# A change to a kernel

A Trainium2 kernel in Tile. Each change is traced through the code before it is run; then its result is given, and at the end why.

## The inputs

From the reference program:

~~~python
kernel_name = 'mk_gnn_resnorm_d4_gnn_r16_8f65f5'
~~~

The reference program's inputs, by name, type and shape:

~~~text
x: float32 [6250, 256]
src: int32 [106250]
dst: int32 [106250]
edge_type_16: int32 [106250]
edge_type_32: int32 [106250]
edge_weight1: float32 [106250, 1]
L0_gnn_W_l: float32 [256, 256]
L0_gnn_b_l: float32 [256]
L0_gnn_W_r: float32 [256, 256]
L0_gnn_gamma: float32 [256]
L0_gnn_beta: float32 [256]
L1_gnn_relvectors: float32 [16, 256]
L1_gnn_w_ih: float32 [768, 256]
L1_gnn_w_hh: float32 [768, 256]
L1_gnn_b_ih: float32 [768]
L1_gnn_b_hh: float32 [768]
L2_gnn_bases: float32 [8, 256, 256]
L2_gnn_w_comp: float32 [32, 8]
L3_gnn_W_qkv: float32 [256, 768]
L3_gnn_W_o: float32 [256, 256]
L3_gnn_ln1_g: float32 [256]
L3_gnn_ln1_b: float32 [256]
L3_gnn_W_i: float32 [256, 1024]
L3_gnn_W_out2: float32 [1024, 256]
L3_gnn_ln2_g: float32 [256]
L3_gnn_ln2_b: float32 [256]
~~~

## The kernel

This version passes the check below. Parts that the changes do not touch are left out, as marked.

~~~python
from contextlib import ExitStack
import numpy as np
import concourse.bass as bass
import concourse.tile as tile
from concourse import mybir
from concourse._compat import with_exitstack
F32 = mybir.dt.float32
F32R = mybir.dt.float32r
BF16 = mybir.dt.bfloat16
I32 = mybir.dt.int32
AF = mybir.ActivationFunctionType
ALU = mybir.AluOpType
# ... lines 13 to 16 left out
PSUM = bass.MemoryType.PSUM
DRAM = bass.MemoryType.DRAM
N, D, E = 6250, 256, 106250
NP = N + 128
K = 16
LB = 43
STEP = 128 * K - LB
G = -(-E // STEP)
# ... lines 25 to 29 left out
WD = WQ + LB + 128
NBAD = 10
# ... lines 32 to 34 left out
    return bass.AP(tensor=ap.tensor, offset=ap.offset, ap=[[0, p]] + [list(s) for s in ap.ap[1:]])
class _Gnn:
    def __init__(self, ctx, tc, a):
        self.ctx, self.tc, self.nc, self.a = ctx, tc, tc.nc, a
    def setup(self):
        nc, a = self.nc, self.a
        cp = self.cp = self.ctx.enter_context(self.tc.tile_pool(name="const", bufs=1))
        dp = self.ctx.enter_context(self.tc.tile_pool(name="dram", bufs=1, space=DRAM))
# ... lines 43 to 45 left out
        self.xq = dp.tile([NP, 4 * D], F32, name="xq")
        self.lanes = dp.tile([G, 4, 128], F32, name="lanes")
        self.pick = dp.tile([G * 4, 128, 2, 4, 128], BF16, name="pick")
# ... lines 49 to 57 left out
        self.slot = ep.tile([128, G, K], I32, name="slot")
# ... lines 59 to 67 left out
        self.ident = cp.tile([128, 128], F32, name="ident")
# ... lines 69 to 72 left out
        raw = cp.tile([128, G + 1], F32, name="raw")
# ... lines 74 to 80 left out
        with self.tc.tile_pool(name="setup", bufs=1) as sp:
# ... lines 82 to 86 left out
        self.w1 = xs.enter_context(self.tc.tile_pool(name="w1", bufs=1))
# ... lines 88 to 125 left out
        st = pool.tile([128, 6], F32, name="st")[0:n]
        nc.vector.bn_stats(st, y)
        mv = pool.tile([128, 2], F32, name="mv")[0:n]
# ... lines 129 to 142 left out
    def layer0(self, background):
# ... lines 144 to 146 left out
        with ExitStack() as ctx:
# ... lines 148 to 179 left out
                        S = sp.tile([128, 128], F32, name="S")
# ... lines 181 to 193 left out
                            pv = ps.tile([128, 2], F32, name="po")
                        S = sp.tile([128, 128], F32, name="S")
# ... lines 196 to 208 left out
                pt = ps.tile([128, 2, 128], F32, name="pt")
# ... lines 210 to 213 left out
                po = ps.tile([128, D], F32, name="po")
# ... lines 215 to 227 left out
                on = wk.tile([128, D], F32, name="on", bufs=2)
                nc.scalar.activation(on, ob, AF.Copy, scale=ss)
                pu = ps.tile([128, 2, 128], F32, name="pt")
# ... lines 231 to 244 left out
            with tc.tile_pool(name="ownp", bufs=1) as op:
# ... lines 246 to 255 left out
            A, B = (self.w1.tile([128, 2], F32, name=n) for n in "AB")
# ... lines 257 to 275 left out
        pt = ps.tile([128, 2, 128], F32, name="pt")[0:G, 0]
# ... lines 277 to 280 left out
    def close_up(self, pp):
# ... lines 282 to 284 left out
        with self.tc.tile_pool(name="close", bufs=1, side="right") as sp:
            for t in range(2):
                n = 4 * min(GB, G - GB * t)
                tile_ = lambda name, dt=I32, w=WD: sp.tile([4 * GB, w], dt, name=name)[0:n]
                def load(name, dt=I32, w=WD + 2):
                    v = tile_(name, dt, w)
                    nc.sync.dma_start(v, a[name][t, 0:n])
                    return v
# ... lines 293 to 306 left out
                sh, n1, m, P = tile_("sh"), tile_("n1", F32, WD + 1), tile_("m"), tile_("P")
# ... lines 308 to 325 left out
                W, A = src[:, 0:WD].bitcast(F32), sh
# ... lines 327 to 340 left out
                P = P[:, 0:WQ]
                def turned(out, v, add=None):
                    pt = pp.tile([128, 4, 128], F32, name="pt")[:, :, 0:n]
# ... lines 344 to 384 left out
        mv = pool.tile([128, 2, 2], F32, name="mvb")
# ... lines 386 to 397 left out
    def activate(self):
        nc, tc, a = self.nc, self.tc, self.a
        A, B = self.AB
# ... lines 401 to 404 left out
        with ExitStack() as ctx:
            pool = lambda n, b, **k: ctx.enter_context(tc.tile_pool(name=n, bufs=b, **k))
            wk, sm, ps = pool("l0k2", 3, reuse_waits="tile"), pool("l0m2", 6), pool("l0p2", 4, space=PSUM)
            ctx.enter_context(tc.manual_schedule(engines=ORDERED))
            xs, rT, pt, mv, hl, yn = self.residuals, {}, {}, {}, {}, {}
            def relu(q):
                rT[q] = wk.tile([128, 2, B3, 128], F32, name="rT")
                for h in range(2):
                    nc.scalar.activation(rT[q][:, h, 0:size(q)], outT[:, q * B3:q * B3 + size(q), h], AF.Relu,
                                         bias=B[:, h:h + 1], scale=A[:, h:h + 1])
# ... lines 415 to 421 left out
            def stats(q):
                mv[q] = sm.tile([128, B3, 2], F32, name="mvs")
                st = sm.tile([128, B3, 6], F32, name="st")
# ... lines 425 to 428 left out
            def root(q):
                nc.scalar.activation(mv[q][:, 0:size(q), 1], mv[q][:, 0:size(q), 1], AF.Sqrt, bias=self.eps(1e-5))
            def shift(q):
                n = size(q)
                nc.vector.reciprocal(mv[q][:, 0:n, 1], mv[q][:, 0:n, 1])
                nc.vector.scalar_tensor_tensor(mv[q][:, 0:n, 0], mv[q][:, 0:n, 0], -1.0, mv[q][:, 0:n, 1], ALU.mult, ALU.mult)
            def norm(q):
                n = size(q)
                nc.scalar.activation(yn[q][:, 0], pt[q][0][:, 0], AF.Identity,
                                     bias=mv[q][:, 0, 0:1], scale=mv[q][:, 0, 1:2])
# ... lines 439 to 443 left out
            def high(q):
                n = size(q)
                hl[q] = wk.tile([128, B3, 2, D], F32R, name="hl")
# ... lines 447 to 459 left out
    def weights1(self, ps):
        nc, tc, a = self.nc, self.tc, self.a
        wp = self.w1
# ... lines 463 to 469 left out
        with tc.tile_pool(name="l1b", bufs=1) as sp:
# ... lines 471 to 477 left out
            for c in range(3):
                pr = ps.tile([128, D], F32, name="po")[0:16]
# ... lines 480 to 488 left out
    def layer1(self):
        nc, tc, a = self.nc, self.tc, self.a
        load = self.weights2()
        with ExitStack() as ctx:
            pool = lambda n, b, **k: ctx.enter_context(tc.tile_pool(name=n, bufs=b, **k))
            wp, ps = pool("l1w", 1), pool("l1p", 1, space=PSUM)
# ... lines 495 to 501 left out
            sp, wk, sm, gp = pool("l1s", 24), pool("l1k", 2), pool("l1m", 4), pool("l1g", 20)
            ctx.enter_context(tc.manual_schedule(engines=ORDERED))
            chunks = [(g, j) for g in range(G) for j in range(OWN)]
            AHEAD = 10
            o, ready = {}, {}
            def fetch(g, j):
# ... lines 508 to 513 left out
                S = sp.tile([128, 128], F32R, name="S")
# ... lines 515 to 518 left out
            def add(g, j):
# ... lines 520 to 522 left out
                t, S, Sb = ready.pop((g, j))
# ... lines 524 to 531 left out
            def rows(g):
                nr = self.node0(g)
                hl = hls[g] = wk.tile([128, 2, D], F32, name="hl", bufs=3)
# ... lines 535 to 540 left out
            def gru(g):
# ... lines 542 to 550 left out
                pt = ps.tile([128, 4, 128], F32, name="pt")
# ... lines 552 to 589 left out
                st = sm.tile([128, 6], F32, name="st6")
                nc.vector.bn_stats(st, y)
                mv = sm.tile([128, 2], F32, name="mv")
# ... lines 593 to 602 left out
            load = load(wk)
# ... lines 604 to 620 left out
    def weights2(self):
        nc, tc, a = self.nc, self.tc, self.a
        st = self.stack2 = ExitStack()
        wp = st.enter_context(tc.tile_pool(name="w2", bufs=1, side="right"))
# ... lines 625 to 629 left out
        def load(pool):
            for b in range(8):
                self.split(pool, bases[:, :, b], a["bases"][b].rearrange("(h p) o -> p h o", p=128))
                yield
            for c in range(0, 3 * D, D):
                self.split(pool, Wqkv[:, :, :, c:c + D], a["Wqkv"].rearrange("(h p) o -> p h o", p=128)[:, :, c:c + D])
                yield
            nc.sync.dma_start(b2, _bc(a["ln2"][1:2]))
            wc = pool.tile([96, 8], F32, name="wc")
            for i in range(3):
                nc.sync.dma_start(wc[32 * i:32 * i + 32], a["wcomp"])
            for i in range(3):
                part = slice(32 * i, 32 * i + 32)
                nc.vector.tensor_copy(wc3[part], wc[part])
                for _ in range(i):
                    nc.vector.tensor_tensor(wc[part], wc[part], wc3[part], ALU.subtract)
                    nc.vector.tensor_copy(wc3[part], wc[part])
            yield
        return load
    def split(self, pool, out, src):
        nc = self.nc
        raw = pool.tile([128, 2, D], F32, name="raw", bufs=1)
        nc.sync.dma_start(raw, src)
        nc.scalar.copy(out[:, 0], raw)
        nc.vector.tensor_tensor(out[:, 1], raw, out[:, 0].bitcast(F32), ALU.subtract)
    def windows(self, pp):
# ... lines 656 to 658 left out
        with self.tc.tile_pool(name="winp", bufs=1) as sp:
# ... lines 660 to 663 left out
                pt = pp.tile([128, 4, 128], F32, name="pt").rearrange("p a b -> p (a b)")[:, 0:(g1 - g0) * K]
# ... lines 665 to 670 left out
    def slots(self, pp):
        nc = self.nc
        with self.tc.tile_pool(name="slotp", bufs=1, side="right") as sp:
# ... lines 674 to 677 left out
            ps = [pp.tile([128, 4, 128], F32, name="pt").rearrange("p a b -> p (a b)")[:, 0:n] for _ in range(2)]
# ... lines 679 to 693 left out
    def layer2(self):
        nc, tc, a = self.nc, self.tc, self.a
        load = self.weights3()
        with ExitStack() as ctx:
            pool = lambda n, b, **k: ctx.enter_context(tc.tile_pool(name=n, bufs=b, **k))
            wp, wk, sm = pool("l2w", 1), pool("l2k", 2), pool("l2m", 4)
            gp = pool("l2g", 13)
# ... lines 701 to 713 left out
            def at(step, rank, f, *args):
                plan.setdefault(step, []).append((rank, f, args))
            class Group:
# ... lines 717 to 816 left out
                def combine(o, q):
                    if q == 0:
                        o.po = ps.tile([128, D], F32, name="po")
# ... lines 820 to 822 left out
                def stats(o, i):
                    if i == 0:
                        o.y = wk.tile([128, D], F32, name="y")
                        nc.vector.scalar_tensor_tensor(o.y, o.po, 0.0, o.x, ALU.max, ALU.add)
                        o.st = sm.tile([128, 6], F32, name="st")
                        nc.vector.bn_stats(o.st, o.y)
                    elif i == 1:
                        o.mv = sm.tile([128, 2], F32, name="mv")
# ... lines 831 to 833 left out
                def norm(o):
# ... lines 835 to 837 left out
                    o.xq = wk.tile([128, 4, D], F32, name="xq")
                    nc.scalar.activation(o.xq[:, 0], o.y, AF.Identity, bias=mv[:, 0:1], scale=mv[:, 1:2])
                def turn(o):
                    o.pt = ps.tile([128, 2, 128], F32, name="pt")
# ... lines 842 to 854 left out
                def query(o, i):
                    if i == 0:
                        o.pq = ps.tile([128, D], F32, name="pt")
# ... lines 858 to 871 left out
            small = [(h, i, j) for i, j in ((0, 0), (0, 1), (1, 0)) for h in range(2)]
            groups = [Group(g) for g in range(G)]
            for i in range(8):
                at(OWN * (4 + i) + 11, 9, next, load, None)
# ... lines 876 to 878 left out
    def sort(self):
        nc, tc, a = self.nc, self.tc, self.a
        W = NSORT // 128
        with ExitStack() as ctx:
            pp = ctx.enter_context(tc.tile_pool(name="sortp", bufs=2, space=PSUM))
# ... lines 884 to 888 left out
            sp = ctx.enter_context(tc.tile_pool(name="sort", bufs=1, side="right"))
# ... lines 890 to 895 left out
            pi = sp.tile([128, 1], I32, name="pi")
            nc.gpsimd.iota(pi, pattern=[[0, 1]], base=0, channel_multiplier=1)
            bit = sp.tile([128, 7], I32, name="bit")
            for m in range(7):
                nc.vector.tensor_scalar(bit[:, m:m + 1], pi, m, 1, ALU.logical_shift_right, ALU.bitwise_and)
# ... lines 901 to 916 left out
            def transpose():
                for q in range(W // 512):
                    pt = pp.tile([128, 4, 128], F32, name="pt")
                    for i in range(4):
                        nc.tensor.transpose(pt[:, i], buf[cur][:, (4 * q + i) * 128:(4 * q + i + 1) * 128], self.ident)
                    nc.scalar.copy(buf[1 - cur][:, q * 512:(q + 1) * 512], pt.rearrange("p a b -> p (a b)"))
            for k in range(1, 18):
# ... lines 924 to 926 left out
                elif k < 10:
# ... lines 928 to 930 left out
                elif k == 10:
# ... lines 932 to 962 left out
    def by_source(self, buf, pp):
# ... lines 964 to 971 left out
        at = lambda off, ap: bass.AP(tensor=keys.tensor, offset=keys.offset + off, ap=ap)
        with tc.tile_pool(name="bysrc", bufs=1) as sp:
# ... lines 974 to 976 left out
            nk = sp.tile([128, G], I32, name="nk")
            nc.sync.dma_start(nk, at(LB, [[0, 128], [STEP, G]]))
# ... lines 979 to 986 left out
            nc.vector.tensor_scalar(nk, nk, 13, 0x1FFF, ALU.logical_shift_right, ALU.bitwise_and)
            n3 = self.n3 = cp.tile([128, G + 1], F32, name="n3")
            nc.vector.tensor_copy(n3[:, 0:G], nk)
# ... lines 990 to 993 left out
            nc.vector.tensor_tensor(rel, ef, n3[:, 0:G, None].to_broadcast([128, G, K]), ALU.subtract)
# ... lines 995 to 1004 left out
            for i, j in ((0, 0), (1, K - 1)):
                col = sp.tile([128, G], F32, name=f"col{i}")
                nc.vector.tensor_copy(col, rel[:, :, j])
                pt = pp.tile([128, 4, 128], F32, name="pt")[0:G, 0]
                nc.tensor.transpose(pt, col, self.ident)
                nc.scalar.copy(ft[:, i], pt)
# ... lines 1011 to 1027 left out
    def pickers(self, g, ps, wk):
        nc = self.nc
        sts = []
        for q in range(6):
            for i in range(4):
                c = 4 * q + i
                if c < K:
                    if i == 0:
                        sts.append(wk.tile([128, 2, 4, 128], BF16, name="st", bufs=6))
# ... lines 1037 to 1040 left out
            if q > 1:
                st, n4 = sts[q - 2], min(4, K - 4 * (q - 2))
                pS = ps.tile([128, 4, 128], BF16, name="pS")
                for i in range(n4):
                    nc.tensor.transpose(pS[:, i], st[:, 0, i], self.identb)
                nc.scalar.copy(st[:, 1, 0:n4], pS[:, 0:n4])
                nc.sync.dma_start(self.pick[g * 4 + q - 2][:, :, 0:n4], st[:, :, 0:n4])
            yield
    def weights3(self):
        nc, tc, a = self.nc, self.tc, self.a
        self.stack3 = ExitStack()
        wp = self.stack3.enter_context(tc.tile_pool(name="l3w", bufs=1))
        def load():
            Wo = wp.tile([128, 2, D], F32, name="Wo")
            nc.sync.dma_start(Wo, a["Wo"].rearrange("(h p) o -> p h o", p=128))
            ln1 = wp.tile([128, 2, 2], F32, name="ln1")
            nc.sync.dma_start(ln1, a["ln1"])
# ... lines 1058 to 1067 stand in the diff
                yield
            steps, carry = [], []
            for i in range(2):
                steps.append(wp.tile([128, 8 * K + 1], F32, name=f"steps{i}"))
# ... lines 1072 to 1091 stand in the diff
            ctx.enter_context(tc.manual_schedule(engines=ORDERED | {mybir.EngineType.Pool}))
            plan = {}
            def at(step, rank, f, *args):
# ... lines 1095 to 1101 stand in the diff
                        at(s + j * 4 // 5 + 33, 3, o.add, j)
                    for q in range(NQ):
# ... lines 1104 to 1110 stand in the diff
                        at(s + p, 2, o.query, p)
                        at(s + p + 2, 3, o.multiply, p)
                    at(s + 14, 6, o.limits)
                    at(s + 19, 1, o.scan)
                    at(s + 21, 1, o.up)
                    at(s + 23, 1, o.across)
                    at(s + 25, 6, o.back)
# ... lines 1118 to 1122 left out
                    at(s + 52, 4, o.project)
                    left = G - 1 - g
                    e = s + K * left
                    last = lambda n, *v: e + v[left] if left < len(v) else s + n
                    at(last(54, 53), 0, o.residual)
                    st = last(56, 53)
                    for i in range(2):
# ... lines 1130 to 1159 stand in the diff
                        o.row = nc.values_load(self_.n3i[0:1, g:g + 1], engines=SP, min_val=0, max_val=N,
                                               skip_runtime_bounds_check_because=CHECKED)
                        Q = wk.tile([128, 2, D], F32, name="Q", bufs=2)
                        nc.sync.dma_start(Q.rearrange("p h d -> p (h d)"), self_.xq[bass.ds(o.row, 128), 2 * D:])
                        o.Q = Q.bitcast(F32R)
                        o.s = wk.tile([128, 8, K], F32, name="s", bufs=3)
                    if j % 4 == 0:
# ... lines 1167 to 1176 stand in the diff
                    for j in range(p, min(p + 2, K)):
                        for h in range(2):
                            nc.tensor.matmul(pq[:, j - p], o.ST[j // 4][:, j % 4], o.Q[:, h], start=h == 0, stop=h == 1)
                def multiply(o, p):
                    q, n = p // 4, min(2, K - p)
                    if p % 4 == 0:
                        o.pr[q] = wk.tile([128, 4, D], F32, name="pr")
                    i = p % 4
                    nc.vector.tensor_tensor(o.pr[q][:, i:i + n], o.pq.pop(p)[:, 0:n], o.t[q][:, i:i + n, 0], ALU.mult)
                def reduce(o, q):
                    n = size(q)
                    nc.vector.tensor_reduce(o.s[:, :, 4 * q:4 * q + n].rearrange("p h j -> p j h"),
                                            o.pr.pop(q)[:, 0:n].rearrange("p j (h d) -> p j h d", h=8), AX.X, ALU.add)
                def limits(o):
                    o.ln = wk.tile([8, 4, 128], F32, name="ln")
                    src = self_.lanes[o.g]
                    nc.sync.dma_start(o.ln, bass.AP(tensor=src.tensor, offset=src.offset, ap=[[0, 8], [128, 4], [1, 128]]))
                    nc.scalar.copy(steps[o.g % 2][:, 0:8 * K].rearrange("p (h j) -> p h j", h=8),
                                   self_.step[:, o.g, None, :].to_broadcast([128, 8, K]))
                def scan(o):
                    st, s = steps[o.g % 2], o.s
                    m1 = wk.tile([128, 8, K], F32, name="m1", bufs=1)
                    nc.vector.tensor_tensor_scan(flat(m1), st[:, 0:8 * K], flat(s), -BIG, ALU.add, ALU.max)
                    m = o.m = wk.tile([128, 8, K], F32, name="m")
                    nc.vector.tensor_tensor_scan(flat(m)[:, ::-1], st[:, 1:][:, ::-1], flat(m1)[:, ::-1], -BIG, ALU.add, ALU.max)
                def up(o):
                    pl = o.pl = ps.tile([128, 512], F32, name="pl")
                    nc.tensor.transpose(pl[0:8, 0:128], o.m[:, :, K - 1], self_.ident)
                    nc.tensor.transpose(pl[0:8, 128:256], o.m[:, :, 0], self_.ident)
                def across(o):
                    up = o.pl[0:8, 0:256].rearrange("p (i n) -> p i n", i=2)
                    ca, ln = carry[o.g % 2], o.ln
                    nc.vector.tensor_tensor(ca[:, 0, 1:128], up[:, 0, 0:127], ln[:, 0, 1:128], ALU.add)
                    nc.vector.tensor_tensor(ca[:, 1, 0:127], up[:, 1, 1:128], ln[:, 1, 0:127], ALU.add)
                    co = o.co = wk.tile([8, 2, 128], F32, name="co", bufs=1)
                    nc.vector.tensor_tensor_scan(co[:, 0], ln[:, 2], ca[:, 0], -BIG, ALU.add, ALU.max)
                    nc.vector.tensor_tensor_scan(co[:, 1][:, ::-1], ln[:, 3][:, ::-1], ca[:, 1][:, ::-1], -BIG, ALU.add, ALU.max)
                def back(o):
                    for i in range(2):
                        nc.tensor.transpose(o.pl[:, 256 + 8 * i:264 + 8 * i], o.co[:, i], self_.ident[0:8, 0:8])
                def weigh(o):
# ... lines 1218 to 1223 left out
                        nc.vector.tensor_tensor(m, m, mm[:, i], ALU.max)
                    nc.vector.tensor_tensor(s, s, m, ALU.subtract)
                def exp(o):
                    nc.scalar.activation(o.s, o.s, AF.Exp, scale=1.0 / 32.0 ** 0.5)
                    o.weights(0)
                def weights(o, q):
                    n = size(q)
# ... lines 1231 to 1240 stand in the diff
                    if q:
                        o.weights(q)
                    vw = o.vw[q]
                    w = o.s[:, :, 4 * q:4 * q + n].rearrange("p h j -> p j h")
                    e = nc.gpsimd if q == NQ - 1 else nc.vector
                    e.tensor_tensor(vw[:, 0:n, 0:D].rearrange("p j (h d) -> p j h d", h=8),
                                            o.t[q][:, 0:n, 1].rearrange("p j (h d) -> p j h d", h=8),
                                            w[:, :, :, None].to_broadcast([128, n, 8, 32]), ALU.mult)
                def add(o, j):
                    if j == 0:
                        o.pa = ps.tile([128, D + 8], F32, name="pa")
                    nc.tensor.matmul(o.pa, o.S[j // 4][:, j % 4], o.vw[j // 4][:, j % 4], start=j == 0, stop=j == K - 1)
                def divide(o, i):
                    if i == 0:
                        o.x = nk.tile([128, D], F32, name="x")
                        nc.sync.dma_start(o.x, self_.xq[bass.ds(o.row, 128), 0:D])
                        o.dn = sm.tile([128, 8], F32, name="dn")
                        nc.vector.tensor_scalar(o.dn, o.pa[:, D:], 1e-30, None, ALU.max)
                    elif i == 1:
                        nc.vector.reciprocal(o.dn, o.dn)
                    else:
                        o.att = nk.tile([128, D], F32, name="att")
                        nc.vector.tensor_tensor(heads(o.att), heads(o.pa[:, 0:D]), o.dn[:, :, None].to_broadcast([128, 8, 32]), ALU.mult)
                def turn_att(o):
                    pt = ps.tile([128, 2, 128], F32, name="pt")
                    for h in range(2):
                        nc.tensor.transpose(pt[:, h], o.att[:, h * 128:(h + 1) * 128], self_.ident)
                    o.T = nk.tile([128, 2, 128], F32, name="T")
                    nc.scalar.copy(o.T, pt)
                def project(o):
                    o.po = ps.tile([128, D], F32, name="pt")
                    for h in range(2):
                        nc.tensor.matmul(o.po, o.T[:, h], Wo[:, h], start=h == 0, stop=h == 1)
                def residual(o):
                    o.y = nk.tile([128, D], F32, name="y")
                    nc.vector.tensor_tensor(o.y, o.po, o.x, ALU.add)
                def stats(o, i):
                    if i == 0:
                        o.six = sm.tile([128, 6], F32, name="st6")
                        nc.vector.bn_stats(o.six, o.y)
                    else:
                        o.mv = sm.tile([128, 2], F32, name="mv", bufs=8)
                        nc.vector.bn_aggr(o.mv, o.six)
# ... lines 1284 to 1322 stand in the diff
                        nc.vector.scalar_tensor_tensor(v, v, mv[:, 0:1], g2, ALU.subtract, ALU.mult)
                    elif i == 1:
                        nc.vector.reciprocal(mv[:, 1:2], mv[:, 1:2])
                    else:
                        nc.vector.scalar_tensor_tensor(v, v, mv[:, 1:2], o.x, ALU.mult, ALU.add)
                def shift(o, i):
                    if i == 0:
                        return nc.vector.reciprocal(o.mv[:, 1:2], o.mv[:, 1:2])
                    nc.vector.scalar_tensor_tensor(o.mv[:, 0:1], o.mv[:, 0:1], -1.0, o.mv[:, 1:2], ALU.mult, ALU.mult)
# ... lines 1332 to 1337 stand in the diff
                for _, f, args in sorted(plan[step], key=lambda e: e[0]):
                    f(*args)
    def note(self, col, v, op=ALU.max):
        self.nc.vector.tensor_reduce(self.bad[0:v.shape[0], col:col + 1], v, AX.XY if len(v.shape) == 3 else AX.X, ALU.max)
    def check_destinations(self):
        nc, tc = self.nc, self.tc
        W = NSORT // 128
        with tc.tile_pool(name="chk", bufs=1) as sp:
# ... lines 1346 to 1351 left out
            nc.vector.tensor_tensor(t, d[:, 1:], d[:, 0:W], ALU.subtract)
# ... lines 1353 to 1367 left out
    def check_sources(self):
        nc, tc = self.nc, self.tc
        with tc.tile_pool(name="chk3", bufs=1) as sp:
            c = sp.tile([128, G], F32, name="c")
            nc.vector.tensor_tensor(c, self.n3[:, 1:], self.n3[:, 0:G], ALU.subtract)
# ... lines 1373 to 1377 left out
    def verdict(self):
        nc, tc = self.nc, self.tc
        with tc.tile_pool(name="ver", bufs=1) as sp, tc.tile_pool(name="verp", bufs=1, space=PSUM) as pp:
# ... lines 1381 to 1385 left out
            pr = pp.tile([1, NBAD], F32, name="pr")
            nc.tensor.transpose(pr, col, self.ident[0:NBAD, 0:NBAD])
            one = sp.tile([1, 1], F32, name="one")
            nc.vector.tensor_reduce(one, pr, AX.X, ALU.add)
# ... lines 1390 to 1392 left out
    def general(self):
# ... lines 1394 to 1399 left out
        with ExitStack() as ctx:
            pool = lambda n, b, **k: ctx.enter_context(tc.tile_pool(name=n, bufs=b, **k))
            wp, wk, ps = pool("gw", 1), pool("gk", 1), pool("gp", 1, space=PSUM)
# ... lines 1403 to 1408 left out
            idb = wp.tile([128, 128], F32, name="low")
            nc.vector.tensor_tensor(idb, self.iof, self.iop, ALU.is_lt)
            def load(name, src, shape, **k):
                t = wp.tile(shape, F32, name=name)
                nc.sync.dma_start(t, src)
                return t
            def fill(acc, v):
                w = acc.shape[1]
                z = wp.tile([128, w], F32, name=f"fill{w}")
                nc.vector.memset(z, v)
                with tc.For_i(0, TR, 128) as i:
                    nc.sync.dma_start(acc[bass.ds(i, 128), :], z)
            def chunk(i, key):
                e = wk.tile([128, 4], I32, name="e")
                nc.sync.dma_start(e, a["edges"][bass.ds(i, 128), :])
# ... lines 1424 to 1427 left out
                pt = ps.tile([128, 128], F32, name="pt")
                nc.tensor.transpose(pt, kb, self.ident)
                M = wk.tile([128, 128], F32, name="M")
# ... lines 1431 to 1435 left out
                nc.vector.tensor_tensor(r[:, 1:2], r[:, 1:2], kf, ALU.subtract)
                nc.vector.tensor_tensor(r[:, 1:2], r[:, 1:2], r[:, 0:1], ALU.mult)
                nc.vector.tensor_tensor(r[:, 1:2], r[:, 1:2], kf, ALU.add)
                row = wk.tile([128, 1], I32, name="row")
                nc.vector.tensor_copy(row, r[:, 1:2])
                return e, M, row
# ... lines 1442 to 1445 left out
            def combine(acc, row, M, v, op=ALU.add):
                w = v.shape[1]
                t = fetch(f"r{w}", acc, row, w)
# ... lines 1449 to 1455 left out
                put(acc, row, t)
            def put(acc, row, t):
                nc.gpsimd.indirect_dma_start(out=acc, out_offset=bass.IndirectOffsetOnAxis(ap=row, axis=0),
# ... lines 1459 to 1463 left out
            def rows(name, table, i, n, w):
                t = wk.tile([128, w], F32, name=name)
                nc.sync.dma_start(t[0:n], table[bass.ds(i, n), :])
                return t
            def turned(name, v, n):
                w = v.shape[1] // 128
                t = wk.tile([128, w, 128], F32, name=name)
                for h in range(w):
                    pt = ps.tile([128, 128], F32, name="pt")
                    nc.tensor.transpose(pt[:, 0:n], v[0:n, h * 128:(h + 1) * 128], self.ident[0:n, 0:n])
                    nc.vector.tensor_copy(t[:, h, 0:n], pt[:, 0:n])
                return t
            def product(out, terms, n):
                for i, (l, r) in enumerate(terms):
                    nc.tensor.matmul(out[0:n], l[:, 0:n], r, start=i == 0, stop=i == len(terms) - 1)
            def norm(y, n, eps):
                mv = self.norm_stats(wk, y[0:n], eps)
                nc.vector.tensor_scalar(y[0:n], y[0:n], mv[:, 0:1], mv[:, 1:2], ALU.subtract, ALU.mult)
# ... lines 1482 to 1484 left out
            with tc.For_i(0, EC, 128) as i:
                e, M, row = chunk(i, 1)
# ... lines 1487 to 1489 left out
                combine(accs[D + 1], row, M, v)
            Wl, Wr = load("gWl", w2(a["WlT"]), [128, 2, D]), load("gWr", w2(a["WrT"]), [128, 2, D])
            bl = load("gbl", _bc(a["bl"]), [128, D])
            gam, bet = load("ggam", _bc(a["bn"][0:1]), [128, D]), load("gbet", _bc(a["bn"][1:2]), [128, D])
            tot = wp.tile([128, 2, D], F32, name="gtot")
            nc.vector.memset(tot, 0.0)
            def sage(i, n):
# ... lines 1497 to 1500 left out
                nc.vector.reciprocal(d[0:n], d[0:n])
                nc.vector.tensor_scalar(g[0:n, 0:D], g[0:n, 0:D], d[0:n], None, ALU.mult)
                gT, xT = turned("gT", g[:, 0:D], n), turned("xT", x, n)
                po = ps.tile([128, D], F32, name="po")
                product(po, list(zip(two(gT), two(Wl))) + list(zip(two(xT), two(Wr))), n)
                o = wk.tile([128, D], F32, name="o")
                nc.vector.tensor_tensor(o[0:n], po[0:n], bl[0:n], ALU.add)
# ... lines 1508 to 1512 left out
                nc.vector.reciprocal(d[0:n], d[0:n])
                nc.vector.tensor_scalar(o[0:n], o[0:n], d[0:n], None, ALU.mult)
                nc.vector.tensor_tensor(tot[0:n, 0], tot[0:n, 0], o[0:n], ALU.add)
                nc.sync.dma_start(mid[bass.ds(i, n), :], o[0:n])
            blocks(sage)
            onem = wp.tile([128, 128], F32, name="onem")
            nc.vector.memset(onem, 1.0)
            mean = wp.tile([128, 2, D], F32, name="gmean")
            def total(j):
                po = ps.tile([128, D], F32, name="po")
                nc.tensor.matmul(po, onem, tot[:, j], start=True, stop=True)
                nc.vector.tensor_scalar(mean[:, j], po, 1.0 / N, None, ALU.mult)
# ... lines 1525 to 1547 left out
            with tc.For_i(0, EC, 128) as i:
                e, M, row = chunk(i, 1)
# ... lines 1550 to 1555 left out
            def gru(i, n):
# ... lines 1557 to 1561 left out
                for out, l, W, b in ((gi, rT, Wih, bih), (gh, hT, Whh, bhh)):
                    for c in range(3):
                        po = ps.tile([128, D], F32, name="po")
# ... lines 1565 to 1582 left out
            with tc.For_i(0, EC, 128) as i:
                e, M, row = chunk(i, 1)
# ... lines 1585 to 1594 left out
            def rgcn(i, n):
# ... lines 1596 to 1598 left out
                po = ps.tile([128, D], F32, name="po")
# ... lines 1600 to 1607 left out
                    pc = ps.tile([128, D], F32, name="po")
# ... lines 1609 to 1614 left out
            with tc.For_i(0, EC, 128) as i:
                e, M, row = chunk(i, 0)
# ... lines 1617 to 1628 left out
                    pt = ps.tile([128, 128], F32, name="pt")
# ... lines 1630 to 1635 left out
            with tc.For_i(0, EC, 128) as i:
                e, M, row = chunk(i, 0)
# ... lines 1638 to 1645 left out
            Wo, Wi = load("gWo", w2(a["Wo"]), [128, 2, D]), load("gWi", w2(a["Wi"]), [128, 2, 1024])
            Wu = load("gWu", w2(a["Wu"]), [128, 8, D])
            lns = [load(f"gln{i}", _bc(r), [128, D]) for i, r in enumerate(
                (a["lnr"][0:1], a["lnr"][1:2], a["ln2"][0:1], a["ln2"][1:2]))]
            def last(i, n):
                g = rows("g264", accs[D + 8], i, n, D + 8)
                x = rows("x", xs[2], i, n, D)
                d = wk.tile([128, 8], F32, name="s8")
                nc.vector.tensor_scalar(d[0:n], g[0:n, D:], 1e-30, None, ALU.max)
                nc.vector.reciprocal(d[0:n], d[0:n])
                o = wk.tile([128, D], F32, name="o")
                nc.vector.tensor_tensor(heads(o)[0:n], heads(g[:, 0:D])[0:n], d[0:n, :, None].to_broadcast([n, 8, 32]), ALU.mult)
                oT = turned("gT", o, n)
                po = ps.tile([128, D], F32, name="po")
                product(po, list(zip(two(oT), two(Wo))), n)
                p = wk.tile([128, D], F32, name="sq")
                nc.vector.tensor_tensor(p[0:n], po[0:n], x[0:n], ALU.add)
                norm(p, n, 1e-12)
                nc.vector.tensor_tensor(p[0:n], p[0:n], lns[0][0:n], ALU.mult)
                nc.vector.tensor_tensor(p[0:n], p[0:n], lns[1][0:n], ALU.add)
                pT = turned("xT", p, n)
                u = wk.tile([128, 1024], F32, name="u1024")
                for c in range(4):
                    pi = ps.tile([128, D], F32, name="po")
                    product(pi, [(pT[:, k], Wi[:, k, c * D:(c + 1) * D]) for k in range(2)], n)
                    nc.scalar.activation(u[0:n, c * D:(c + 1) * D], pi[0:n], AF.Gelu)
                uT = turned("zT", u, n)
                po = ps.tile([128, D], F32, name="po")
                product(po, list(zip(two(uT), two(Wu))), n)
                y = wk.tile([128, D], F32, name="y")
                nc.vector.tensor_tensor(y[0:n], po[0:n], p[0:n], ALU.add)
                norm(y, n, 1e-12)
                nc.vector.tensor_tensor(y[0:n], y[0:n], lns[2][0:n], ALU.mult)
                nc.vector.tensor_tensor(y[0:n], y[0:n], lns[3][0:n], ALU.add)
                nc.vector.tensor_tensor(y[0:n], y[0:n], x[0:n], ALU.add)
                norm(y, n, 1e-5)
                nc.sync.dma_start(a["out"][bass.ds(i, n), :], y[0:n])
# ... lines 1683 to 1740 left out
def _layout(x, src, dst, edge_type_16, edge_type_32, edge_weight1, **w):
    src, dst = np.asarray(src), np.asarray(dst)
    pick = STEP * np.arange(G)[:, None] + np.arange(128 * K)[None]
# ... lines 1744 to 1750 left out
        at = STEP * np.arange(2 * GB)[:, None] + (0 if same else WQ) * np.arange(4)[None]
# ... lines 1752 to 1806 left out
~~~

## The check

Each version is built for the chip and then run in the instruction-level simulator with its race detector on. The run must end, and the outputs must be finite and agree with the reference within bounds. A version can fail by a data race, a semaphore race, a deadlock, NaN or inf, wrong values, a read of memory that it has not written, or a refusal by the build. The simulator fills memory that was never written with NaN and refuses most reads of bytes that still belong to an earlier tile. Tile gives a tile its slot at its first write; tiles of one tag take their slots in the order in which the code first writes them, while other ready work may be reordered; a deadlock over slots is found when the kernel is built. The race detector takes semaphore waits and drains, with what follows from them, as order. Queue order serves between TensorE's matmuls and transposes, except in the row-tile case below; on another engine it does not order a compute instruction's write after an earlier compute instruction's read, whatever the distance. It also counts as data races, when nothing orders them, two engines on one PSUM bank and 32-partition quadrant, reads included; two matmuls from different row tiles of one tiling mode into one bank and quadrant; and two Pool instructions in which different Q7 cores both read or both write the same 16 partitions, the cores being counted from each operand's start partition. A wait on an engine's compute instruction covers its earlier compute instructions. Most reads of SBUF or PSUM bytes last written under another tensor's name are refused, padding included.

## Change 1, to the kernel above

~~~diff
--- before.py
+++ after.py
@@ -1058,10 +1058,6 @@
             g2 = wp.tile([128, D], F32, name="g2")
             nc.sync.dma_start(g2, _bc(a["ln2"][0:1]))
             yield
-            Wi = wp.tile([128, 2, 1024], F32, name="Wi")
-            for h in range(2):
-                nc.sync.dma_start(Wi[:, h], a["Wi"][128 * h:128 * h + 128])
-                yield
             Wu = wp.tile([128, 8, D], F32, name="Wu")
             for h in range(0, 8, 4):
                 nc.sync.dma_start(Wu[:, h:h + 4], a["Wu"].rearrange("(h p) o -> p h o", p=128)[:, h:h + 4])
@@ -1072,20 +1068,23 @@
                 nc.vector.memset(steps[i][:, 8 * K:], -BIG)
                 carry.append(wp.tile([8, 2, 128], F32, name=f"carry{i}"))
                 nc.vector.memset(carry[i], -BIG)
-            self.w3 = Wo, Wi, Wu, ln1, g2, steps, carry
+            self.w3 = Wo, Wu, ln1, g2, steps, carry
             yield
         return load()
     def layer3(self):
         nc, tc, a = self.nc, self.tc, self.a
         NQ = -(-K // 4)
-        AHEAD = 8
+        AHEAD = 6
+        PAIRED = (G - 5) // 2 * 2
         self.eps(1e-12)
         with ExitStack() as ctx:
             pool = lambda n, b, **k: ctx.enter_context(tc.tile_pool(name=n, bufs=b, reuse_waits="tile", **k))
-            wk, sm, nk = pool("l3k", 2), pool("l3m", 3), pool("l3n", 2)
-            gp = pool("l3g", 11)
+            wp, wk, sm, nk = pool("l3v", 1), pool("l3k", 2), pool("l3m", 3), pool("l3n", 2)
+            gp = pool("l3g", 10)
             ps = pool("l3p", 1, space=PSUM)
-            Wo, Wi, Wu, ln1, g2, steps, carry = self.w3
+            Wo, Wu, ln1, g2, steps, carry = self.w3
+            Wi = wp.tile([128, 2, 2, 1024], F32R, name="Wi")
+            small = [(h, i, j) for i, j in ((0, 0), (0, 1), (1, 0)) for h in range(2)]
             flat = lambda v: v.rearrange("p h j -> p (h j)")
             heads = lambda v: v.rearrange("p (h d) -> p h d", h=8)
             size = lambda q: min(4, K - 4 * q)
@@ -1095,7 +1094,7 @@
                 plan.setdefault(step, []).append((rank, f, args))
             class Group:
                 def __init__(o, g):
-                    o.g, o.t, o.st, o.ST, o.S, o.vw, o.pq, o.pr = g, {}, {}, {}, {}, {}, {}, {}
+                    o.g, o.t, o.st, o.ST, o.S, o.vw, o.pq, o.pr, o.u = g, {}, {}, {}, {}, {}, {}, {}, {}
                     s = K * g
                     for j in range(K):
                         at(s + j - AHEAD, 0, o.fetch, j)
@@ -1104,7 +1103,7 @@
                         at(s + 4 * q - 11, 0, o.sources, q)
                         at(s + 4 * q - 7, 5, o.turn, q)
                         at(s + 4 * q + 5, 4, o.reduce, q)
-                        at(s + 3 * q + 21, 5, o.pick, q)
+                        at(s + 3 * q + 22, 5, o.pick, q)
                         at(s + 3 * q + 27, 5, o.spread, q)
                         at(s + (31, 34, 36, 37)[q], 4, o.scale, q)
                     for p in range(0, K, 2):
@@ -1130,30 +1129,44 @@
                         at(st, 2 + i, o.stats, i)
                     at(last(60, 54), 7, o.root, 1e-12)
                     ce = last(64, 55)
-                    at(ce, 4.5, o.center, 0)
-                    at(ce + 1, 1, o.center, 1)
-                    at(last(66, 57), 4, o.turn_pre)
-                    wi, n = last(69, 59, 55), 4 if left < 2 else 2
-                    for c in range(0, 8, n):
-                        at(wi + c, 4, o.widen, c, n)
-                    na = last(75, 66, 60)
-                    for c in range(9):
-                        at(na + (c // 2 if left < 2 else c), 4, o.narrow, c)
-                    st = last(87, 72, 66, 52)
+                    for i in range(3):
+                        at(ce + (i > 1), (4.5, 4.7, 0)[i], o.center, i)
+                    at(last(67, 57), 4, o.turn_pre)
+                    if g < PAIRED and g % 2 == 0:
+                        late = 16
+                    elif g < PAIRED:
+                        late = 0
+                        at(s + 70, 2.5, o.split)
+                        at(s + 77, 4.2, o.keep)
+                        for c in range(8):
+                            at(s + 72 + 4 * c, 4, o.widen2, c)
+                        for n in range(16):
+                            at(s + 80 + n // 4 * 8 + (0, 1, 3, 4)[n % 4], 4.3, o.narrow2, n)
+                        at(s + 107, 4, o.copy2)
+                    else:
+                        late = 0
+                        wi, n = last(0, 59, 55, 38, 29, 20), 4 if left < 2 else 2
+                        for c in range(0, 8, n):
+                            at(wi + c, 4, o.widen, c, n)
+                        na = last(0, 66, 60, 45, 36, 27)
+                        for c in range(9):
+                            at(na + c // 2, 4, o.narrow, c)
+                    s += late
+                    st = last(108, 72, 66, 52, 42, 33)
                     for i in range(2):
-                        at(st, 3 * i, o.stats, i)
-                    at(last(92, 73, 73, 54), 7, o.root, 1e-12)
-                    se = last(99, 75, 75, 59, 49)
+                        at(st, 2.5 + 2.5 * i, o.stats, i)
+                    at(last(108, 73, 73, 54, 44, 44), 7, o.root, 1e-12)
+                    se = last(115, 75, 75, 59, 49, 48)
                     for i in range(3):
                         at(se, 2 + 1.5 * i, o.second, i)
-                    st = last(102, 76, 76, 60, 51)
+                    st = last(118, 76, 76, 60, 51, 50)
                     for i in range(2):
                         at(st, 2.5 + i, o.stats, i)
-                    at(last(108, 77, 77, 73, 54), 7, o.root, 1e-5)
-                    sh = last(112, 78, 78, 75, 58)
+                    at(last(124, 77, 77, 73, 54, 54), 7, o.root, 1e-5)
+                    sh = last(128, 78, 78, 75, 58, 58)
                     for i in range(2):
                         at(sh, 2.5 + 1.5 * i, o.shift, i)
-                    at(last(114, 79, 79, 76, 60), 6, o.store)
+                    at(last(130, 79, 79, 76, 60, 60), 6, o.store)
                 def fetch(o, j):
                     g, q = o.g, j // 4
                     if j == 0:
@@ -1167,10 +1180,10 @@
                         o.t[q] = gp.tile([128, 4, 2, D], F32, name="t")
                     self_.gather(o.t[q][:, j % 4].rearrange("p h d -> p (h d)"), self_.kv[0:N], self_.idx3[:, g, j:j + 1])
                 def sources(o, q):
-                    o.st[q] = wk.tile([128, 4, 128], BF16, name="st", bufs=3)
+                    o.st[q] = wk.tile([128, 4, 128], BF16, name="st")
                     nc.sync.dma_start(o.st[q][:, 0:size(q)], self_.pick[o.g * 4 + q][:, 1, 0:size(q)])
                 def turn(o, q):
-                    o.ST[q] = wk.tile([128, 4, 128], F32R, name="ST", bufs=4)
+                    o.ST[q] = wk.tile([128, 4, 128], F32R, name="ST", bufs=3)
                     nc.scalar.copy(o.ST[q][:, 0:size(q)], o.st[q][:, 0:size(q)])
                 def query(o, p):
                     pq = o.pq[p] = ps.tile([128, 2, D], F32, name="pq", bufs=3)
@@ -1231,10 +1244,10 @@
                     vw = o.vw[q] = wk.tile([128, 4, D + 8], F32, name="vw", bufs=3)
                     nc.scalar.copy(vw[:, 0:n, D:], o.s[:, :, 4 * q:4 * q + n].rearrange("p h j -> p j h"))
                 def pick(o, q):
-                    o.st[q] = wk.tile([128, 4, 128], BF16, name="sb", bufs=3)
+                    o.st[q] = wk.tile([128, 4, 128], BF16, name="sb")
                     nc.sync.dma_start(o.st[q][:, 0:size(q)], self_.pick[o.g * 4 + q][:, 0, 0:size(q)])
                 def spread(o, q):
-                    o.S[q] = wk.tile([128, 4, 128], F32, name="S", bufs=4)
+                    o.S[q] = wk.tile([128, 4, 128], F32, name="S", bufs=3)
                     nc.scalar.copy(o.S[q][:, 0:size(q)], o.st[q][:, 0:size(q)])
                 def scale(o, q):
                     n = size(q)
@@ -1284,39 +1297,73 @@
                 def root(o, e):
                     nc.scalar.activation(o.mv[:, 1:2], o.mv[:, 1:2], AF.Sqrt, bias=self_.eps(e))
                 def center(o, i):
-                    if i == 0:
-                        return nc.vector.reciprocal(o.mv[:, 1:2], o.mv[:, 1:2])
-                    nc.vector.tensor_scalar(o.y, o.y, o.mv[:, 0:1], o.mv[:, 1:2], ALU.subtract, ALU.mult)
+                    if i < 2:
+                        return o.shift(i)
+                    nc.scalar.activation(o.y, o.y, AF.Identity, bias=o.mv[:, 0:1], scale=o.mv[:, 1:2])
                 def turn_pre(o):
-                    pre = o.pre = nk.tile([128, 2, 128], F32, name="pre")
+                    n = o.g % 2 if o.g < PAIRED else 0
+                    if n:
+                        o.pre, o.hl = groups[o.g - 1].pre, groups[o.g - 1].hl
+                    else:
+                        o.pre = nk.tile([128, 2, 2, 128], F32, name="pre")
+                        if o.g < PAIRED:
+                            o.hl = nk.tile([128, 2, 2, 2, 128], F32R, name="hl")
                     pt = ps.tile([128, 512], F32, name="pl")[:, 0:256].rearrange("p (h n) -> p h n", h=2)
                     for h in range(2):
                         nc.tensor.transpose(pt[:, h], o.y[:, h * 128:(h + 1) * 128], self_.ident)
                     for h in range(2):
-                        nc.scalar.activation(pre[:, h], pt[:, h], AF.Identity, bias=ln1[:, h, 1:2], scale=ln1[:, h, 0:1])
+                        nc.scalar.activation(o.pre[:, h, n], pt[:, h], AF.Identity, bias=ln1[:, h, 1:2], scale=ln1[:, h, 0:1])
+                    if o.g < PAIRED:
+                        nc.scalar.copy(o.hl[:, 0, :, n], o.pre[:, :, n])
+                def split(o):
+                    nc.vector.tensor_tensor(o.hl[:, 1], o.pre, o.hl[:, 0].bitcast(F32), ALU.subtract)
+                def keep(o):
+                    o.pu = ps.tile([128, 2, D], F32, name="pu")
+                    for n in range(2):
+                        for h in range(2):
+                            nc.tensor.matmul(o.pu[:, n, h * 128:(h + 1) * 128], o.pre[:, h, n], self_.ident,
+                                             start=n + h == 0, stop=False)
+                def widen2(o, c):
+                    if c % 2 == 0:
+                        o.pi = ps.tile([128, 2, D], F32, name="pi")
+                    for k, (h, i, j) in enumerate(small):
+                        nc.tensor.matmul(o.pi[:, c % 2], Wi[:, i, h, c * 128:(c + 1) * 128],
+                                         o.hl[:, j, h].rearrange("p g n -> p (g n)"), start=k == 0, stop=k == 5)
+                    if c % 2:
+                        o.u[c // 2] = nk.tile([128, 2, D], F32, name="u", bufs=3)
+                        nc.scalar.activation(o.u[c // 2], o.pi, AF.Gelu)
+                def narrow2(o, n):
+                    c, i = n // 2, n % 2
+                    nc.tensor.matmul(o.pu[:, i], o.u[c // 2][:, c % 2, i * 128:(i + 1) * 128], Wu[:, c], start=False, stop=n == 15)
+                def copy2(o):
+                    y = nk.tile([128, 2, D], F32, name="yb")
+                    nc.scalar.copy(y, o.pu)
+                    for p, i in ((groups[o.g - 1], 0), (o, 1)):
+                        p.y = y[:, i]
+                        p.load_x()
+                def load_x(o):
+                    o.x = nk.tile([128, D], F32, name="xb")
+                    nc.sync.dma_start(o.x, self_.xq[bass.ds(o.row, 128), D:2 * D])
                 def widen(o, c, n):
-                    if c == 0:
-                        o.u = nk.tile([128, 8, 128], F32, name="u")
-                    if n == 2:
-                        pi = ps.tile([128, 2, 128], F32, name="pi")
-                    else:
-                        pi = ps.tile([128, 2, D], F32, name="pq", bufs=3).rearrange("p i (j n) -> p (i j) n", j=2)
+                    if c % 4 == 0:
+                        o.u[c // 4] = nk.tile([128, 2, D], F32, name="u", bufs=3).rearrange("p i (j n) -> p (i j) n", j=2)
+                    pi = ps.tile([128, 2, D], F32, name="pi" if n == 2 else "pq", bufs=1 if n == 2 else 3)
+                    pi = pi.rearrange("p i (j n) -> p (i j) n", j=2)[:, 0:n]
                     for i in range(n):
                         for h in range(2):
-                            nc.tensor.matmul(pi[:, i], Wi[:, h, (c + i) * 128:(c + i + 1) * 128], o.pre[:, h],
+                            nc.tensor.matmul(pi[:, i], self_.Wi[:, h, (c + i) * 128:(c + i + 1) * 128], o.pre[:, h, 0],
                                              start=h == 0, stop=h == 1)
-                    nc.scalar.activation(o.u[:, c:c + n], pi, AF.Gelu)
+                    nc.scalar.activation(o.u[c // 4][:, c % 4:c % 4 + n], pi, AF.Gelu)
                 def narrow(o, c):
                     if c == 0:
-                        o.po = ps.tile([128, D], F32, name="pu")
+                        o.po = ps.tile([128, 2, D], F32, name="pu")[:, 0]
                     if c < 8:
-                        return nc.tensor.matmul(o.po, o.u[:, c], Wu[:, c], start=c == 0, stop=False)
+                        return nc.tensor.matmul(o.po, o.u[c // 4][:, c % 4], Wu[:, c], start=c == 0, stop=False)
                     for h in range(2):
-                        nc.tensor.matmul(o.po[:, h * 128:(h + 1) * 128], o.pre[:, h], self_.ident, start=False, stop=h == 1)
-                    o.y = nk.tile([128, D], F32, name="y2", bufs=3)
+                        nc.tensor.matmul(o.po[:, h * 128:(h + 1) * 128], o.pre[:, h, 0], self_.ident, start=False, stop=h == 1)
+                    o.y = nk.tile([128, 2, D], F32, name="yb")[:, 0]
                     nc.scalar.copy(o.y, o.po)
-                    o.x = nk.tile([128, D], F32, name="xb")
-                    nc.sync.dma_start(o.x, self_.xq[bass.ds(o.row, 128), D:2 * D])
+                    o.load_x()
                 def second(o, i):
                     v, mv = o.y, o.mv
                     if i == 0:
@@ -1332,6 +1379,20 @@
                 def store(o):
                     nc.scalar.activation(o.y, o.y, AF.Identity, bias=o.mv[:, 0:1], scale=o.mv[:, 1:2])
                     nc.sync.dma_start(a["out"][bass.ds(o.row, 128), :], o.y)
+            def load(i):
+                self_.raw = nk.tile([128, 2, D], F32, name="u", bufs=3).rearrange("p i n -> p (i n)")
+                nc.sync.dma_start(self_.raw, a["Wi"][128 * (i // 2):128 * (i // 2) + 128, i % 2 * 512:i % 2 * 512 + 512])
+            def parts(i):
+                to = lambda j: Wi[:, j, i // 2, i % 2 * 512:i % 2 * 512 + 512]
+                nc.scalar.copy(to(0), self_.raw)
+                nc.vector.tensor_tensor(to(1), self_.raw, to(0).bitcast(F32), ALU.subtract)
+            def whole():
+                self_.Wi = gp.tile([128, 4, 2, D], F32, name="t").rearrange("p i j n -> p (i j n)").rearrange("p (h n) -> p h n", h=2)
+                nc.sync.dma_start(self_.Wi, a["Wi"].rearrange("(h p) n -> p h n", p=128))
+            for i in range(4):
+                at(40 + 8 * i, 0, load, i)
+                at(46 + 8 * i, 4, parts, i)
+            at(K * (G - 1) + 5, 0, whole)
             self_ = self
             groups = [Group(g) for g in range(G)]
             for step in sorted(plan):
~~~

### Trace

1. Hunks in order.
 - weights3: drops the F32 `Wi` (2×1024×4 = 8 KiB) and its two DMAs. `w3` loses an entry.
 - layer3 head: `AHEAD` 8 to 6, new `PAIRED`, new pool `l3v`, `gp` 11 to 10, new F32R `Wi` [128,2,2,1024], `small`.
 - Group: new dict `o.u`; `pick` moves from +21 to +22.
 - Plan: pairs get `split`, `keep`, `widen2`, `narrow2`, `copy2`; the last groups keep `widen`/`narrow`; many offsets change.
 - Tags `st`, `sb` 3 to 2; `ST`, `S` 4 to 3.
 - `center` becomes reciprocal, shift and an Identity activation; `pre` doubles; `hl`, `u`, `yb` new or reshaped; `y2` gone; `pu`, `pi` become whole banks.
 - New `load`, `parts`, `whole` fill the weights.

2. Constants. `STEP` = 128·16 − 43 = 2005. 52·2005 = 104260 is below 106250, and 53·2005 = 106265 covers it, so G = 53. `PAIRED` = (53−5)//2·2 = 48. Groups 0..47 are paired, and 48..52 have left = 4..0. For group g, s = 16g, and e = s + 16·left = 832 for every g.

3. PSUM space. Tags pq (3), pl, pa, pt, pi, pu take one bank each: 8 banks of 2 KiB. `pu` and `pi` at [128,2,256] F32 are exactly 2048 bytes. That fits.

4. SBUF change: weights +16−8 KiB, `gp` −8, st/ST/sb/S −1−2−1−2, `pre` +2, `hl` +8, `u` 8 to 6, `y2` −3, `yb` +4. The sum is +3 KiB. The total cannot be formed from the printed lines, so no verdict rests on it.

5. Who writes `Wi` before `widen2`? `load` runs at 40, 48, 56, 64 and `parts` at 46, 54, 62, 70, through three `u` slots. The first `widen2` is g=1 at 16+72 = 88. All four 128-row by 512-column pieces are written before it. `parts` writes `to(0)` on ScalarE, then VectorE reads it; Tile places the wait from the recorded dependency. Closed.

6. Does `whole` find its `t` slot? It is at 16·52+5 = 837, tile index 211 of the tag (g=52 q=3 comes after, at 838). Ten back is index 201, g=50 q=1, last read by `scale` at 800+34 = 834. For index 212, ten back is g=50 q=2, read at 836. In the steady state q=3 of g is fetched at 16g+6, and its predecessor g−2, q=1 is scaled at 16g+2. Both close.

7. Smaller rings. `S` with 3: `spread` q=3 at s+36 needs the S of q=0, whose last `add` j=3 is at s+33+2 = 35. `ST` with 3: `turn` q=3 at s+5 needs q=0, last used by `query(2)` at s+2. `sb`: `pick` q=2 at s+28, `spread` q=0 at s+27. `st`: `sources` q=2 at s−3, `turn` q=0 at s−7. All release before reuse.

8. `keep` and the bank bits. Only `n + h == 0` has `start`; it clears the whole bank, and the other three blocks find clear bits and overwrite. The Trainium skill's PSUM page gives exactly that rule for groups on disjoint columns. The later `narrow2` matmuls with `start=False` accumulate. Legal.

9. Order of `narrow2` against `copy2`. The plan has `at(s + 80 + n // 4 * 8 + (0, 1, 3, 4)[n % 4], 4.3, o.narrow2, n)` and `at(s + 107, 4, o.copy2)`. Run n:
 - n=0: s+80. n=3: s+84.
 - n=7: s+88+4 = s+92.
 - n=12: s+104. n=13: s+105.
 - n=14: s+104+3 = s+107, rank 4.3.
 - n=15: s+104+4 = s+108.
 `for _, f, args in sorted(plan[step], key=lambda e: e[0])` emits `copy2` (s+107, rank 4) ahead of n=14 and n=15. Is some later copy made? No: `copy2` alone writes `yb` for pairs. Hence `nc.scalar.copy(y, o.pu)` reads the sum without chunk c = 7 of both groups. By this order, 48 of 53 groups would lose an eighth of the down projection. The read itself is of written bits, so it is neither NaN nor unwritten.

10. What does this do to the single `pu` slot? Next pair: `keep` at s+32+77 = s+109, after n=15 at s+108. Pairs follow each other without a cycle.

11. The hand-over from g=47 to g=48. For g=47, s = 752: `copy2` at 859, n=14 at 859 rank 4.3, n=15 at 860. For g=48, left = 4: `na = last(0, 66, 60, 45, 36, 27)` gives 832+27 = 859, so `narrow(0)` is at 859, rank 4. That is emitted before n=14 of g=47. `narrow(0)` does `o.po = ps.tile([128, 2, D], F32, name="pu")[:, 0]` and its matmul is the first write of a new `pu` tile, bufs=1. The old `pu` is released only after all its accessors, including matmuls n=14 and n=15 of g=47.

12. Can TensorE run n=14 first? layer3 has `tc.manual_schedule(engines=ORDERED | {mybir.EngineType.Pool})`. The definition of `ORDERED` stands in left-out lines; the ranked plan, which interleaves matmuls step by step, presumes TensorE in it. Then `narrow(0)` waits for a slot that two later instructions of the same ordered queue must free. That is a cycle, and the build looks for exactly this. Were TensorE free to reorder, this cycle would not close, and step 9's missing chunk would remain.

13. Other late groups: g=48 `narrow` runs 859..863; g=49 `na` = 868, g=50 877, g=51 892, g=52 898, each after the former group's last step. `u`: g=48 `widen` at 852 reuses slots whose g=47 readers ended at 844. `yb`, `hl` and `xb` rotate with margin.

14. Weighing. Two faults come from one line: `narrow2` ends at s+108 while `copy2` and group 48's first `pu` write stand at s+107. The slot cycle on `pu` is found while the kernel is built, ahead of any value comparison. The forecast is a deadlock over the `pu` slot.

Verdict before the run: it deadlocks (chance of passing: 3 in 100).

### Result

The version deadlocked.

~~~text
DeadlockException: Deadlock detected!
Tile xb_55460 (needed by I-55461, InstDMACopy from kernel.py::1346) is waiting for a slot of tag 'xb' (without tag= or offset=, a tile's tag is its name) of pool 'l3n' (bufs=2); all of that tag's slots are held by xb_55408, xb_55410.
Tile pu_55412 (needed by I-55413, InstMatmult from kernel.py::1361) is waiting for a slot of tag 'pu' (without tag= or offset=, a tile's tag is its name) of pool 'l3p' (bufs=1); all of that tag's slots are held by pu_54990.
Tile sb_55470 (needed by I-55471, InstDMACopy from kernel.py::1248) is waiting for a slot of tag 'sb' (without tag= or offset=, a tile's tag is its name) of pool 'l3k' (bufs=2); all of that tag's slots are held by sb_55389, sb_55430.
If the tiles on a line above must be live at the same time, raise bufs= for their tag or give some of them another tag.
  line 1864, in kernel: with tile.TileContext(nc) as tc:
~~~

## Trying a fix

Steps 9, 11 and 12 found this fault: pu_55412 is the first write of group 48's `narrow(0)` at step 859, while pu_54990 still awaits group 47's last `narrow2` calls at 859 and 860. The `xb` and `sb` lines likely follow, queued behind it. Same slip on `yb`: group 49 needs a slot at 872, freed at 882.

~~~diff
--- before.py
+++ after.py
@@ -1142,5 +1142,5 @@
                             at(s + 72 + 4 * c, 4, o.widen2, c)
                         for n in range(16):
-                            at(s + 80 + n // 4 * 8 + (0, 1, 3, 4)[n % 4], 4.3, o.narrow2, n)
+                            at(s + 78 + n // 4 * 8 + (0, 1, 3, 4)[n % 4], 4.3, o.narrow2, n)
                         at(s + 107, 4, o.copy2)
                     else:
@@ -1362,5 +1362,5 @@
                     for h in range(2):
                         nc.tensor.matmul(o.po[:, h * 128:(h + 1) * 128], o.pre[:, h, 0], self_.ident, start=False, stop=h == 1)
-                    o.y = nk.tile([128, 2, D], F32, name="yb")[:, 0]
+                    o.y = gp.tile([128, 4, 2, D], F32, name="t")[:, 0, 0]
                     nc.scalar.copy(o.y, o.po)
                     o.load_x()
~~~

`narrow2` now runs from s+78, after `keep` at s+77 and each Gelu, to s+106, before `copy2` at s+107; group 48 then finds `pu` free. The last five `y` tiles take `t` slots whose gathers are consumed by then, so no space is added. Group 48's `xb` waits at 863 for the reads at 867, which need no later sync DMA in the printed lines. Left-out steps and the longer life of `o.row` remain risks. Chance of passing: 77 in 100.

The patched version passed the check.

The pass confirms that `pu` is freed in time and that two `xb` slots suffice, so group 48's load only waits. The patch cures the fault: it moves `narrow2` two steps earlier and keeps the pairing. Neither hunk was tested alone, so the `yb` slip rests on the recount, and it takes ScalarE to be in the left-out `ORDERED`. The patched version was not run on a chip.

## Why change 1 failed

With one slot and a fixed order on an engine, no access that frees the old tile may stand behind the first write of the next in that engine's queue, or depend on an instruction that does. The rule comes from Tile's slots together with `manual_schedule`. Before the change each group finished its own `narrow` and its copy before the next group's began: group 48 ran from 843 to 851 and group 49 from 859. The change spread a pair's `narrow2` calls over 29 steps and left the single groups' starting step unaligned with its end.

On a chip. The build stops while the instructions are being ordered, so no program exists and nothing reaches a chip.

The trace in hindsight. Right, and by the right cause: steps 11 and 12 decided it. Step 13 is false where it says that `yb` and `xb` rotate with margin; for `hl` it holds. Group 48 wants an `xb` at 863, but the pair's two are read until 867: a wait, and no fault, since the patched version passes with two slots. Group 49 wants a `yb` at 872, but the pair's slot is held until 882; by the code that is a second cycle, not run alone. Step 12 rested on the left-out `ORDERED`; the message supports its reading that the order binds TensorE. Step 9's second fault, `copy2` ahead of chunk 7, is real by the code but not run; the patched version does not have it, since n=15 falls at s+106 and `copy2` at s+107.

To carry over. When a step plan is re-timed under a fixed engine order, list for each tag with few slots the step and rank of the last access to the old tile and of the first write to the next, above all where paired groups hand over to single ones. A last access planned after that write closes a cycle only if it stands in the same ordered queue or depends in any way, also through other queues, on the write or on something behind it there; otherwise, as with `xb` here, the write only waits.
